# A change to a kernel

A Trainium2 kernel in raw Bass. Each change is traced through the code before it is run; then its result is given, and at the end why.

## The inputs

From the reference program:

~~~python
kernel_name = 'mk_prb_d2_jaxref_r8_1b3f9f'
~~~

The reference program's inputs, by name, type and shape:

~~~text
L0_attn_seq: float32 [4, 256, 256]
L0_attn_w_norm: float32 [256]
L0_attn_w_qkv: float32 [256, 6144]
L0_attn_w_out: float32 [2048, 256]
L0_attn_pm: float32 [2, 32, 16, 64]
L0_ffn_weight: float32 [256, 256]
L0_ffn_bias: float32 [256]
L0_ffn_ln_gamma: float32 [256]
L0_ffn_ln_beta: float32 [256]
L1_attn_w_qkv: float32 [2560, 256]
L1_attn_w_o: float32 [256, 2048]
L1_ffn_w_fc: float32 [1024, 256]
L1_ffn_w_proj: float32 [256, 1024]
~~~

## The kernel

This version passes the check below. Parts that the changes do not touch are left out, as marked.

~~~python
from contextlib import ExitStack
import numpy as np
import concourse.bass as bass
from concourse import mybir
F32 = mybir.dt.float32
F32R = mybir.dt.float32r
BF16 = mybir.dt.bfloat16
ALU = mybir.AluOpType
ACT = mybir.ActivationFunctionType
AX = mybir.AxisListType
P = 128
B, SEQ, DIM = 4, 256, 256
KC = DIM // P
H, DH = 32, 64
HKV = 4
HG = H // HKV
HC = H * DH // P
QKV1 = (H + 2 * HKV) * DH
FF = 4 * DIM
# ... lines 20 to 25 left out
RING = 6
ITS = B * HKV
UNITS = 6
N_UNITS = ITS * UNITS
# ... lines 30 to 46 left out
    return c
ORDER = ([("wq0T", j) for j in range(HC // 2)] + [("yT0", b) for b in range(B)]
# ... lines 49 to 55 stand in the diff
            "out0": "dve", "fcT": "act", "yT1": "dve"}
HI = {u: sum(w in ("qkvT", "yT1") for w, _ in ORDER[:n + 1]) for u, n in UNIT.items()}
def released(engine, n):
    return sum(RELEASES[what] == engine for what, _ in ORDER[:n + 1])
def build(nc, seq, w_qkv0, w_out0, pm, w_ffn0, bias0, w_qkv1, w_o1, w_fc, w_proj, vec, const, out):
    with ExitStack() as ctx:
        def sb(name, shape, dt=F32):
            return ctx.enter_context(nc.sbuf_tensor(name, shape, dt))
        def sem(name):
            return ctx.enter_context(nc.semaphore(name))
        bank = [ctx.enter_context(nc.psum_tensor(f"bank{i}", [P, 512], F32)) for i in range(8)]
# ... lines 67 to 81 left out
        winv = sb("winv", [P, 4])
        neg_magic = sb("neg_magic", [P, 1])
        table_use = sb("table_use", [P, 2])
# ... lines 85 to 89 left out
        def at(name, offset, shape, dt=F32):
            ends[0] = max(ends[0], offset + 4 * int(np.prod(shape[1:])))
            return nc.alloc_sbuf_tensor_at(name, shape, dt, offset=base + offset)
        K = 1024
        y0 = at("y0", 0, [P, B, 2, DIM])
        qkvT = [at(f"qkvT_{w}", 20 * K * i, [P, KC, QKV1], F32R) for i, w in enumerate(("hi", "lo"))]
# ... lines 96 to 98 left out
        woT = [at(f"woT_{w}", 72 * K + 16 * K * i, [P, HC, DIM], F32R) for i, w in enumerate(("hi", "lo"))]
# ... lines 100 to 103 left out
        wout0 = at("wout0", 88 * K, [P, HC, DIM])
        wq0 = at("wq0", 104 * K, [P, KC, H * DH])
# ... lines 106 to 127 stand in the diff
        ffn0T = at("ffn0T", 174 * K, [P, KC, DIM], F32R)
        pmn = at("pmn", 176 * K, [H, 2, 2, 2, DH])
# ... lines 130 to 135 left out
        ld = {n: sem("ld_" + n) for n in ("x", "cst", "vec", "bias", "pm", "ffn0", "wout", "qkv", "o", "fc", "proj", "rope")}
        ld_wq0 = [sem(f"ld_wq0_{i}") for i in range(WQ0_PIECES)]
        s_dve = sem("s_dve")
        filled = sem("filled")
        rel = {"act": sem("rel_act"), "dve": sem("rel_dve")}
# ... lines 141 to 143 left out
        const_done = sem("const_done")
        y0_done, y1_done = sem("y0_done"), sem("y1_done")
        sum_in, sum_out = sem("sum_in"), sem("sum_out")
        tern0, tern_fc, tern_proj = sem("tern0"), sem("tern_fc"), sem("tern_proj")
        lo0_done, y1_last = sem("lo0_done"), sem("y1_last")
        proj_full, proj_copied = sem("proj_full"), sem("proj_copied")
        zeroed, pm_full, blk_done = sem("zeroed"), sem("pm_full"), sem("blk_done")
        gT_done, g_T = sem("gT_done"), sem("g_T")
        g_mm, g_done, m_full, m_done = sem("g_mm"), sem("g_done"), sem("m_full"), sem("m_done")
# ... lines 153 to 159 stand in the diff
        raw_done, rope_done, split_done = sem("raw_done"), sem("rope_done"), sem("split_done")
        turn_landed = [sem(f"turn_landed{i}") for i in range(2)]
        placed = [sem(f"placed{i}") for i in range(2)]
        s_full, s_max, s_exp, t_full, t_hi, t_lo, pv_done = (sem(n) for n in
                                                             ("s_full", "s_max", "s_exp", "t_full", "t_hi", "t_lo", "pv_done"))
        v_hi, v_done, rs_done, s_norm, o_hi, o_done = sem("v_hi"), sem("v_done"), sem("rs_done"), sem("s_norm"), sem("o_hi"), sem("o_done")
# ... lines 166 to 189 stand in the diff
        def has_landed(engine, n):
            engine.wait_ge(placed[n % 2], 16 * sum(moves(m) for m in range(n % 2, n + 1, 2)))
        def rotated(n):
            return 2 * n + 1
        def filled_by(engine, f):
            b, n = PLACE[f]
            engine.wait_ge(full[b], n + 1)
            return bank[b]
# ... lines 198 to 203 stand in the diff
            c, h = ((1, 0), (1, 2), (0, 0), (0, 4), (1, 4), (1, 6))[u]
            return c, 2 if c else 4, h, P * (1 + c)
        def unit_columns(u):
            c, heads, h, _ = unit_heads(u)
            return slice(8 * c + h, 8 * c + h + heads)
        GROUPS = ((0, 1), (2,), (3,), (4, 5))
# ... lines 210 to 219 left out
            return [w[:, j:j + 2, P * c:P * c + P] for w in oT[it % 2]]
        def group_bank():
# ... lines 222 to 238 stand in the diff
        def norm1(engine, b):
            for t in (2 * b, 2 * b + 1):
# ... lines 241 to 244 left out
        def _(sp):
# ... lines 246 to 251 left out
            for i in range(WQ0_PIECES):
                sp.dma_start(wq0[:, :, piece * i:piece * i + piece],
                             wq0_cols[:, :, piece * i:piece * i + piece]).then_inc(ld_wq0[i], 16)
                if i == 0:
                    sp.dma_start(x[:, :, :, :], seq.rearrange("b (p e) d -> p b e d", e=2)).then_inc(ld["x"], 16)
            sp.dma_start(nat_ffn0[:, :, :], w_ffn0.rearrange("(c p) i -> p c i", p=P)).then_inc(ld["ffn0"], 16)
            sp.dma_start(nat_fc[:, :, :], w_fc.rearrange("(c p) n -> p c n", p=P)).then_inc(ld["fc"], 16)
            sp.dma_start(nat_proj[:, :, :], w_proj.rearrange("(c p) n -> p c n", p=P)).then_inc(ld["proj"], 16)
# ... lines 260 to 266 stand in the diff
                sp.wait_ge(raw_done, n + 1)
                if n >= 2:
                    sp.wait_ge(rope_done, rotated(n - 2))
                d = DH // 2
                for at_row in range(0, P, DH):
                    lower, upper = slice(at_row, at_row + d), slice(at_row + d, at_row + DH)
                    sp.dma_start(turned[lower, n % 2, :], raw[upper, n % 2, :]).then_inc(turn_landed[n % 2], 16)
                    sp.dma_start(turned[upper, n % 2, :], raw[lower, n % 2, :]).then_inc(turn_landed[n % 2], 16)
            def place_heads(n):
                what, *which = BLOCKS[n]
# ... lines 277 to 282 stand in the diff
                    b = which[0]
                    if b >= 2:
                        sp.wait_ge(s_full, (b - 1) * HKV * UNITS)
                for w in range(2):
                    for s in range(2):
                        src = split[s][DH * w:DH * w + DH, n % 2, :, :].bitcast(F32)
# ... lines 289 to 306 left out
        def _(act):
            act.dma_start(vecs[:, :, :], vec).then_inc(ld["vec"], 16)
            act.dma_start(m0[2 * H:2 * H + 1, :], bias0.rearrange("(a n) -> a n", a=1)).then_inc(ld["bias"], 16)
            def unit(what, j=0):
                n = UNIT[(what, j)]
                act.wait_ge(filled, n + 1)
                return bank[n % RING]
# ... lines 314 to 316 left out
            for w, blk in enumerate((blk_k, blk_v)):
                own = blk[:, :].rearrange("p (c n) -> p c n", n=68)
# ... lines 319 to 340 left out
            nc.scalar.activation(ffn0T[:, :, :], ps[:, :].rearrange("p (k n) -> p k n", k=KC),
                                 ACT.Identity, bias=neg_magic[:, 0:1]).then_inc(rel["act"], 1)
            def fc_T(j):
                ps = unit("fcT", j)
                nc.scalar.activation(fcT[:, :, 256 * j:256 * j + 256], ps[:, :].rearrange("p (k n) -> p k n", k=KC),
                                     ACT.Identity, bias=neg_magic[:, 0:1]).then_inc(rel["act"], 1)
            act.wait_ge(e_in, 1)
            nc.scalar.activation(small[:, 1, :], small[:, 0, :], ACT.Exp).then_inc(e_out, 1)
# ... lines 349 to 356 stand in the diff
                for k in range(KC):
                    ins = nc.scalar.activation(xT[0][:, k, SEQ * b:SEQ * b + SEQ].rearrange("p (t e) -> p t e", e=2),
                                               ps[:, k, :, :], ACT.Copy)
                ins.then_inc(hi_done, 1)
            for what, j in ORDER[UNIT[("fcT", 2)]:UNIT[("yT1", 2)]]:
                if what == "fcT":
                    fc_T(j)
                elif what == "probT0":
                    ps = unit("probT0")
                    nc.scalar.activation(probT0[0:2 * H, :], ps[0:2 * H, :], ACT.Copy).then_inc(rel["act"], 1)
                elif what == "qkvT":
# ... lines 368 to 382 stand in the diff
                    ins = nc.scalar.activation(ffn_h[t][:, 512 * half:512 * half + 512],
                                               bank[2 * (t % 2) + half][:, :], ACT.Gelu, scale=ffac[:, t, 0:1])
                ins.then_inc(f_gelu, 1)
            def hidden_hi(t, half):
                if 0 <= t < TILES:
                    act.wait_ge(f_T, 2 * t + half + 1)
                    nc.scalar.activation(hT[t % 2][0][:, 4 * half:4 * half + 4, :],
                                         hidden_bank(t, half)[:, :].rearrange("p (k n) -> p k n", k=4),
                                         ACT.Copy).then_inc(f_hi, 1)
            def hidden_y(t):
                act.wait_ge(f_norm, t + 1)
                nc.scalar.activation(ffn_h[t][:, :], ffn_h[t][:, :], ACT.Identity, bias=ffac[:, t, 4:5],
                                     scale=ffac[:, t, 3:4]).then_inc(f_y, 1)
            def proj_hi(j):
# ... lines 397 to 428 stand in the diff
                    act.wait_ge(t_full, n - 2)
                act.wait_ge(s_max, n + 1)
                _, heads, _, wide = unit_heads(u)
# ... lines 432 to 437 left out
            def probs_T(n):
                act.wait_ge(t_full, n + 1)
                if n >= 4:
                    act.wait_ge(pv_done, (n - 4) // UNITS * 4 + GROUP_OF[(n - 4) % UNITS] + 1)
                nc.scalar.activation(probT[0][:, n % 4, :], bank[2 + n % 2][:, :], ACT.Copy).then_inc(t_hi, 1)
# ... lines 443 to 451 stand in the diff
                    probs(n)
# ... lines 453 to 468 stand in the diff
            def root(a, n):
                pool.wait_ge(root_in, n)
                pool.tensor_tensor(a, a, neg_half[:, 0:a.shape[1], 0:a.shape[2]], ALU.pow).then_inc(root_out, 1)
            def own(ins, n):
                ins.then_inc(rope_done, 1)
                pool.wait_ge(rope_done, n)
# ... lines 475 to 484 left out
            def rope_products(n):
                at = C_KC if BLOCKS[n][0] == "k" else C_QC
                cos, sin = (cst[:, a:a + SEQ].rearrange("p (j t) -> p j t", j=1).to_broadcast([P, 2, SEQ]) for a in (at, at + SEQ))
                whole, half, a, z = (t[:, n % 2, :].rearrange("p (j t) -> p j t", j=2) for t in (raw, turned, rope_a, rope_b))
                pool.wait_ge(raw_done, n + 1)
                pool.tensor_tensor(a, whole, cos, ALU.mult)
                pool.wait_ge(turn_landed[n % 2], 64 * (n // 2 + 1))
                own_done(pool.tensor_tensor(z, half, sin, ALU.mult))
            def rope_sums(n):
                if n >= 2:
                    has_landed(pool, n - 2)
                a, z = (t[:, n % 2, :].rearrange("p (j t) -> p j t", j=2) for t in (rope_a, rope_b))
                hi, lo = (t[:, n % 2, :, :] for t in split)
                pool.tensor_tensor(hi, a, z, ALU.add)
                own_done(pool.tensor_tensor(a, a, z, ALU.add))
# ... lines 500 to 513 stand in the diff
        def _(dve):
            count = [0]
# ... lines 516 to 521 left out
            def unit(what, j=0):
                n = UNIT[(what, j)]
                dve.wait_ge(filled, n + 1)
                return bank[n % RING]
# ... lines 526 to 560 left out
            def ternary(w, inverse):
                link(dve.tensor_scalar(w, w, inverse, 1.0, ALU.mult, ALU.min))
                return dve.tensor_scalar(w, w, -1.0, MAGIC, ALU.max, ALU.add)
# ... lines 564 to 605 left out
            dve.tensor_reduce(wsum[:, 2:3], nat_proj[:, :, :], AX.XY, ALU.add, apply_absolute_value=True).then_inc(sum_in, 1)
            dve.wait_ge(m_full, 1)
            dve.tensor_copy(m0[0:2 * H, :], bank[6][0:2 * H, 0:DIM]).then_inc(m_done, 1)
            dve.wait_ge(sum_out, 2)
            link(dve.tensor_scalar(wscale[:, 2:3], bank[7][:, 2:3], 1.0 / (DIM * FF), None, ALU.mult))
            link(dve.tensor_scalar(winv[:, 2:3], wscale[:, 2:3], EPS_BIT, None, ALU.add))
# ... lines 612 to 618 stand in the diff
            def y1_lo(b):
                ps = unit("yT1", b)[:, :].rearrange("p (k e t) -> p k t e", k=KC, e=2)
                dve.wait_ge(hi_done, HI[("yT1", b)])
                for k in range(KC):
                    at = slice(SEQ * b, SEQ * b + SEQ)
                    ins = dve.tensor_tensor(xT[1][:, k, at].rearrange("p (t e) -> p t e", e=2), ps[:, k, :, :],
                                            xT[0][:, k, at].bitcast(F32).rearrange("p (t e) -> p t e", e=2), ALU.subtract)
                ins.then_inc(rel["dve"], 1)
            for j in range(2):
                qkv_lo(j)
            for what, b in ORDER[UNIT[("out0", 0)]:UNIT[("yT1", 2)]]:
# ... lines 630 to 633 left out
                else:
# ... lines 635 to 639 left out
                    own = slice(2 * b, 2 * b + 2)
# ... lines 641 to 652 left out
            def hidden_stats(t):
                dve.wait_ge(f_gelu, t + 1)
                dve.bn_stats(fstat[:, t, 0:6], ffn_h[t][:, 0:512])
                link(dve.bn_stats(fstat[:, t, 6:12], ffn_h[t][:, 512:1024]))
                link(dve.bn_aggr(fmv[:, t, :], fstat[:, t, :]))
                fm, fv = fmv[:, t, 0:1], fmv[:, t, 1:2]
                ask(ffac[:, t, 1:2], fv, EPS_BIT)
                link(dve.reciprocal(ffac[:, t, 2:3], fv))
                link(dve.tensor_tensor(ffac[:, t, 2:3], ffac[:, t, 2:3], fv, ALU.mult))
            def hidden_factors(t):
                dve.wait_ge(root_out, t + B + 3)
                link(dve.tensor_scalar(ffac[:, t, 3:4], ffac[:, t, 1:2], ffac[:, t, 2:3], wscale[:, 2:3], ALU.mult, ALU.mult))
                dve.tensor_scalar(ffac[:, t, 4:5], ffac[:, t, 3:4], fmv[:, t, 0:1], -1.0, ALU.mult, ALU.mult).then_inc(f_norm, 1)
            def hidden_lo(t, half):
                dve.wait_ge(f_hi, 2 * t + half + 1)
                dve.tensor_tensor(hT[t % 2][1][:, 4 * half:4 * half + 4, :], hidden_bank(t, half)[:, :].rearrange("p (k n) -> p k n", k=4),
                                  hT[t % 2][0][:, 4 * half:4 * half + 4, :].bitcast(F32), ALU.subtract).then_inc(f_lo, 1)
            def ffn_add(t):
                dve.wait_ge(f_out, t + 1)
# ... lines 672 to 713 stand in the diff
                dve.tensor_reduce(neg_max[n // UNITS % 2][:, unit_columns(n % UNITS)],
                                  bank[n % 2][:, :].rearrange("p (h k) -> p h k", h=heads),
                                  AX.X, ALU.max, negate=True).then_inc(s_max, 1)
            def normalise(n):
                dve.wait_ge(s_exp, n + 1)
                _, heads, _, wide = unit_heads(n % UNITS)
                own = unit_columns(n % UNITS)
                par = n // UNITS % 2
# ... lines 722 to 726 left out
            def probs_lo(n):
                dve.wait_ge(t_hi, n + 1)
                hi, lo = (w[:, n % 4, :] for w in probT)
                dve.tensor_tensor(lo, bank[2 + n % 2][:, :], hi.bitcast(F32), ALU.subtract).then_inc(t_lo, 1)
            def heads_lo(it, i):
                dve.wait_ge(o_hi, it * 4 + i + 1)
                hi, lo = group_place(it, i)
                dve.tensor_tensor(lo, group_bank(), hi.bitcast(F32), ALU.subtract).then_inc(o_done, 1)
            def add_out(b):
# ... lines 736 to 742 stand in the diff
                    normalise(n - 1)
                if 2 <= n < N_UNITS + 2:
                    probs_lo(n - 2)
# ... lines 746 to 754 stand in the diff
            def ring(what, j=0):
                n = UNIT[(what, j)]
                if n >= RING:
                    engine = RELEASES[ORDER[n - RING][0]]
                    pe.wait_ge(rel[engine], released(engine, n - RING))
                return bank[n % RING]
            def transposes(ps, blocks):
                for j, a in enumerate(blocks):
                    ins = pe.transpose(ps[:, P * j:P * j + P], a, ident)
                return ins
# ... lines 765 to 808 left out
            ins.then_inc(filled, 1)
            pe.wait_ge(ld["wout"], 16)
            for c in range(HC):
                ins = pe.matmul(bank[6][0:2 * H, 0:DIM], blk_v[:, 64 * c:64 * c + 64], wout0[:, c, :],
                                start=c == 0, stop=c == HC - 1)
# ... lines 814 to 820 stand in the diff
                transposes(ps, [nat_fc[:, c, P * k:P * k + P] for k in range(KC) for c in (2 * j, 2 * j + 1)]).then_inc(filled, 1)
            pe.wait_ge(ld["qkv"], 16)
            qkv_T(0)
            pe.wait_ge(sum_in, 2)
            pe.matmul(bank[7][:, 2:3], ones, wsum[:, 2:3], start=True, stop=True).then_inc(sum_out, 1)
# ... lines 826 to 848 left out
            def y1_T(b):
                ps = ring("yT1", b)
                if b < B - 1:
                    pe.wait_ge(y1_done, b + 1)
                else:
                    pe.wait_ge(y1_last, 1)
                transposes(ps, [y1[:, b, e, P * k:P * k + P] for k in range(KC) for e in range(2)]).then_inc(filled, 1)
# ... lines 856 to 862 left out
            def fc(t):
                if t >= 2:
                    pe.wait_ge(f_gelu, t - 1)
                col = SEQ * (t // 2) + t % 2
                for half in range(2):
                    n = 0
                    for k in range(KC):
                        for s in range(2):
                            ins = pe.matmul(bank[2 * (t % 2) + half][:, :], xT[s][:, k, col:col + 2 * P - 1:2],
                                            fcT[:, k, 512 * half:512 * half + 512], start=n == 0, stop=n == 3)
                            n += 1
                ins.then_inc(f_fc, 1)
            def hidden_T(t, half):
                pe.wait_ge(f_y, t + 1)
                if t == ALONE and half == 1:
                    pe.wait_ge(f_gelu, TILES)
                elif t > ALONE:
                    pe.wait_ge(f_lo, 2 * t + half - 1)
                elif t or half:
                    pe.wait_ge(f_lo, 2 * t + half)
                transposes(hidden_bank(t, half), [ffn_h[t][:, P * k:P * k + P] for k in range(4 * half, 4 * half + 4)]).then_inc(f_T, 1)
            def proj(t):
                pe.wait_ge(f_lo, 2 * t + 2)
                if t >= 1:
                    pe.wait_ge(f_add, t)
                n = 0
                for k in range(FF // P):
                    for s in range(2):
                        ins = pe.matmul(bank[5][:, 0:DIM], hT[t % 2][s][:, k, :], projT[:, k, :],
# ... lines 892 to 907 stand in the diff
                if at >= 2:
                    emptied(pe, FILL[at - 2])
# ... lines 910 to 915 stand in the diff
                        for k in range(KC):
                            at = cols + P * j
                            ins = pe.matmul(bank[place][:, SEQ * j:SEQ * j + SEQ], qkvT[w][:, k, at:at + P],
                                            xT[s][:, k, SEQ * b:SEQ * b + SEQ], start=i == 0, stop=i == 5)
                            i += 1
# ... lines 921 to 926 stand in the diff
                    for s, w in W:
                        for k in range(KC):
                            at = SEQ * b + P * c
                            ins = pe.matmul(bank[place][:, 256 * c:256 * c + 256], xT[s][:, k, at:at + P],
# ... lines 931 to 939 stand in the diff
                        project_heads(f, f[1], H * DH)
                    else:
                        project_values(f, f[1])
            pe.wait_ge(rel["act"], released("act", len(ORDER) - 1))
            pe.wait_ge(rel["dve"], released("dve", UNIT[("yT1", 0)]))
            def proj_T(j):
                if j == 0:
                    pe.wait_ge(tern_proj, 1)
                if j < 2:
                    pe.wait_ge(rel["dve"], released("dve", len(ORDER) - 1))
                else:
# ... lines 951 to 986 stand in the diff
                if u == 0 or u == 3:
                    has_landed(pe, BLOCK["q", it, u // 3])
                if u == 0 and g == 0:
                    has_landed(pe, BLOCK["k", b])
# ... lines 991 to 997 stand in the diff
                    for s in range(2):
                        pe.matmul(ps[:, keys * j:keys * j + keys], qT[it % 2][:, h + j, P * c:P * c + P], kT[b % 2][:, g, s, 0:keys],
# ... lines 1000 to 1002 left out
                          skip_group_check=True).then_inc(s_full, 1)
            def prob_T(n):
# ... lines 1005 to 1010 stand in the diff
                units = [it * UNITS + u for u in GROUPS[i]]
                pe.wait_ge(t_lo, units[-1] + 1)
# ... lines 1013 to 1030 left out
            def project_out(it, half):
# ... lines 1032 to 1038 left out
                for e in range(2):
                    for s, w in W:
                        for j in (2 * half, 2 * half + 1):
                            first = g == 0 and half == 0 and e == 0 and (s, w) == (0, 0) and j == 0
                            final = g == HKV - 1 and half == 1 and e == 1 and (s, w) == (0, 1) and j == 3
                            ins = pe.matmul(bank[BANK_OUT][:, DIM * e:DIM * e + DIM], oT[it % 2][s][:, j, e:e + 2 * P - 1:2],
# ... lines 1045 to 1052 stand in the diff
                if 2 <= n < N_UNITS + 2:
                    prob_T(n - 2)
                if group_at(n):
                    heads_out(*group_at(n))
                if n < N_UNITS:
# ... lines 1058 to 1063 stand in the diff
_VECS = ["L0_ffn_ln_gamma", "L0_ffn_ln_beta", "L0_attn_w_norm"]
def kernel(**inputs):
# ... lines 1066 to 1081 left out
~~~

## The check

Each version is built for the chip and then run in the instruction-level simulator with its race detector on. The run must end, and the outputs must be finite and agree with the reference within bounds. A version can fail by a data race, a semaphore race, a deadlock, NaN or inf, wrong values, a read of memory that it has not written, or a refusal by the build. The simulator fills memory that was never written with NaN and refuses most reads of bytes that still belong to an earlier tile. The race detector takes semaphore waits and drains, with what follows from them, as order. Queue order serves between TensorE's matmuls and transposes, except in the row-tile case below; on another engine it does not order a compute instruction's write after an earlier compute instruction's read, whatever the distance. It also counts as data races, when nothing orders them, two engines on one PSUM bank and 32-partition quadrant, reads included; two matmuls from different row tiles of one tiling mode into one bank and quadrant; and two Pool instructions in which different Q7 cores both read or both write the same 16 partitions, the cores being counted from each operand's start partition. A wait on an engine's compute instruction covers its earlier compute instructions. Most reads of SBUF or PSUM bytes last written under another tensor's name are refused, padding included.

## Change 1, to the kernel above

~~~diff
--- before.py
+++ after.py
@@ -49,7 +49,7 @@
          + [("ffn0T", 0), ("score0", 0)] + [("fcT", j) for j in range(FF // 256)]
          + [("qkvT", 0), ("probT0", 0), ("qkvT", 1)]
          + [("out0", 0), ("out0", 1), ("qkvT", 2), ("out0", 2), ("yT1", 0), ("out0", 3), ("yT1", 1), ("yT1", 2), ("yT1", 3)])
-RING_QKV = 3
+RING_QKV = (8, 0, 1)
 assert len(ORDER) % RING == 0
 UNIT = {key: n for n, key in enumerate(ORDER)}
 RELEASES = {"yT0": "act", "ffn0T": "act", "wq0T": "act", "score0": "dve", "qkvT": "dve", "probT0": "act",
@@ -106,22 +106,22 @@
         y1 = at("y1", 104 * K, [P, B, 2, DIM])
         ffn_h = [at(f"ffn_h{t}", k * K, [P, FF]) for t, k in enumerate((104, 112, 108, 116, 128, 132, 112, 116))]
         oT = [[at(f"oT{i}_{w}", k * K + 4 * K * j, [P, 4, SEQ], F32R) for j, w in enumerate(("hi", "lo"))]
-              for i, k in enumerate((112, 64))]
+              for i, k in enumerate((148, 64))]
         nat_qkv = at("nat_qkv", 120 * K, [P, QKV1 // P, DIM])
         qT = [at(f"qT{i}", 120 * K + 8 * K * i, [P, HG, SEQ], F32R) for i in range(2)]
         raw = at("raw", 136 * K, [P, 2, 512])
         hT = [[at(f"hT{i}_{w}", 140 * K + 8 * K * i + 4 * K * j, [P, FF // P, P], F32R) for j, w in enumerate(("hi", "lo"))]
               for i in range(2)]
-        prob = [at(f"prob{i}", 140 * K + 2 * K * i, [P, 512]) for i in range(3)]
-        probT = [at(f"probT_{w}", k * K, [P, 4, 512], F32R) for w, k in (("hi", 104), ("lo", 146))]
+        prob = [at(f"prob{i}", 56 * K + 2 * K * i, [P, 512]) for i in range(3)]
+        probT = [at(f"probT_{w}", k * K, [P, 4, 512], F32R) for w, k in (("hi", 104), ("lo", 112))]
         yT_full = at("yT_full", 156 * K, [P, B, 512])
         split = [at(f"split_{w}", 156 * K + 4 * K * i, [P, 2, 2, SEQ], F32R) for i, w in enumerate(("hi", "lo"))]
         nat_proj = at("nat_proj", 164 * K, [P, 2, FF])
         rope_a = at("rope_a", 164 * K, [P, 2, 512])
         rope_b = at("rope_b", 168 * K, [P, 2, 512])
         nat_fc = at("nat_fc", 180 * K, [P, FF // P, DIM])
-        nat_o = at("nat_o", 172 * K, [P, 2, H * DH])
-        kT = [at(f"kT{i}", k * K, [P, HKV, 2, SEQ], F32R) for i, k in enumerate((172, 56))]
+        nat_o = at("nat_o", 188 * K, [P, 2, H * DH])
+        kT = [at(f"kT{i}", k * K, [P, HKV, 2, SEQ], F32R) for i, k in enumerate((172, 140))]
         turned = at("turned", 180 * K, [P, 2, 512])
         v = [at(f"v{i}", 188 * K + 4 * DH * 33 * i, [P, 33 * DH], F32R) for i in range(2)]
         nat_ffn0 = at("nat_ffn0", 172 * K, [P, 2, DIM])
@@ -153,7 +153,7 @@
         e_in, e_out, prob0 = sem("e_in"), sem("e_out"), sem("prob0")
         f_fac, f_fc, f_gelu, f_norm, f_y, f_T, f_hi, f_lo, f_out, f_add = (
             sem("f_" + n) for n in ("fac", "fc", "gelu", "norm", "y", "T", "hi", "lo", "out", "add"))
-        sh_full, sh_hi, sh_done = sem("sh_full"), sem("sh_hi"), sem("sh_done")
+        sh_hi, sh_done = sem("sh_hi"), sem("sh_done")
         full = {6: sem("full6"), 7: sem("full7")}
         out_full, out_added = sem("out_full"), sem("out_added")
         v_zero = sem("v_zero")
@@ -166,24 +166,30 @@
         stored = sem("stored")
         block = ctx.enter_context(nc.Block())
         BANK_O, BANK_OUT = 4, 5
+        TILES = 8
+        ALONE = 5
+        STEPS = TILES + 4
         def of_batch(it):
             return it // HKV, it % HKV
         def fills_at(it, u):
             b, g = of_batch(it)
             if u == 5 and it + 2 < ITS:
-                return [("q", it + 2, 0)]
+                return [("q", it + 2, 0)] + ([("k", b + 1)] if g == 1 and b + 1 < B else [])
             if u == 0 and it + 1 < ITS:
                 return [("q", it + 1, 1)]
-            if u == 4 and g == 1 and b + 1 < B:
-                return [("k", b + 1)]
             if u == 4 and g == 2 and b + 1 < B:
                 return [("v", b + 1)]
             return []
-        PREPARE_STEPS = {5: [("k", 0)], 6: [("q", 0, 0)], 8: [("v", 0)], 9: [("q", 0, 1)], 11: [("q", 1, 0)]}
-        FILL = ([f for step in sorted(PREPARE_STEPS) for f in PREPARE_STEPS[step]]
+        SPARE_EARLY = {2: [("qkvT", 5)], 3: [("woT", 0)], 4: [("woT", 3)], 5: [("woT", 6), ("woT", 7)]}
+        SPARE_LATE = {0: [("qkvT", 9), ("qkvT", 2)], 1: [("qkvT", 3), ("qkvT", 4)], 2: [("qkvT", 6), ("qkvT", 7), ("k", 0)],
+                      3: [("woT", 1), ("woT", 2)], 4: [("woT", 4), ("woT", 5), ("q", 0, 0)], 5: [("q", 0, 1)], 6: [("v", 0)],
+                      7: [("q", 1, 0)]}
+        SLOTS_AT = {8: (0,), 9: (1,), 10: (2,), 11: (3,)}
+        FILL = ([f for step in range(TILES) for part in (SPARE_EARLY, SPARE_LATE) for f in part.get(step, ())]
                 + [f for it in range(ITS) for u in range(UNITS) for f in fills_at(it, u)])
+        SHADE = {f: n for n, f in enumerate(f for f in FILL if f[0] in ("qkvT", "woT"))}
         PLACE = {f: (6 + n % 2, n // 2) for n, f in enumerate(FILL)}
-        BLOCKS = [f for f in FILL if f[0] != "v"]
+        BLOCKS = [f for f in FILL if f[0] in ("q", "k")]
         BLOCK = {f: n for n, f in enumerate(BLOCKS)}
         def moves(n):
             return 8 if BLOCKS[n][0] == "k" else 4
@@ -198,6 +204,8 @@
         def emptied(engine, f):
             if f[0] == "v":
                 engine.wait_ge(v_done, f[1] + 1)
+            elif f in SHADE:
+                engine.wait_ge(sh_done, SHADE[f] + 1)
             else:
                 engine.wait_ge(raw_done, BLOCK[f] + 1)
         def unit_heads(u):
@@ -222,17 +230,11 @@
             return bank[BANK_O][:, 0:2 * P].rearrange("p (j q) -> p j q", q=P)
         def v_blocks(par):
             return v[par][:, 0:32 * DH].rearrange("p (g c w z d) -> p g c w z d", g=HKV, c=2, w=2, z=2)
-        TILES = 8
-        ALONE = 5
-        STEPS = TILES + 4
-        SHADE = [("qkvT", j) for j in range(RING_QKV, QKV1 // 256)] + [("woT", j) for j in range(HC // 2)]
-        SHADE_EARLY = {2: (4,), 3: (7,), 4: (10,), 5: (13, 14)}
-        SHADE_LATE = {0: (0, 1), 1: (2, 3), 2: (5, 6), 3: (8, 9), 4: (11, 12)}
         def hidden_bank(t, half):
-            return bank[2 if half and t >= ALONE else 4]
-        def shade_places(n):
-            what, j = SHADE[n]
-            src = bank[6 + n % 2][:, :].rearrange("p (k n) -> p k n", k=2)
+            return bank[3 if half and t >= ALONE else 4]
+        def shade_places(f):
+            what, j = f
+            src = bank[PLACE[f][0]][:, :].rearrange("p (k n) -> p k n", k=2)
             if what == "qkvT":
                 return [w[:, :, 256 * j:256 * j + 256] for w in qkvT], src
             return [w[:, 2 * j:2 * j + 2, :] for w in woT], src
@@ -260,7 +262,6 @@
             sp.dma_start(wout0[:, :, :], w_out0.rearrange("(c p) n -> p c n", p=P)).then_inc(ld["wout"], 16)
             sp.dma_start(nat_qkv[:, :, :], w_qkv1.rearrange("(c p) n -> p c n", p=P)).then_inc(ld["qkv"], 16)
             sp.dma_start(cst[:, C_QC:C_ALL], const[:, C_QC:C_ALL]).then_inc(ld["rope"], 16)
-            sp.wait_ge(filled, UNIT[("out0", B - 1)] + 1)
             sp.dma_start(nat_o[:, :, :], w_o1.rearrange("(c p) n -> p c n", p=P)).then_inc(ld["o"], 16)
             rows = out.rearrange("b (p e) d -> p b e d", e=2)
             def turn_halves(n):
@@ -277,6 +278,8 @@
                 sp.wait_ge(split_done, n + 1)
                 if what == "q":
                     it, half = which
+                    if n < 2:
+                        sp.wait_ge(sh_done, len(SHADE))
                     if it >= 2:
                         sp.wait_ge(s_full, (it - 2) * UNITS + 3 * half + 3)
                 else:
@@ -349,8 +352,8 @@
             fc_T(0)
             fc_T(1)
             def qkv_hi(j):
-                ps = unit("qkvT", j)
-                nc.scalar.activation(qkvT[0][:, :, 256 * j:256 * j + 256], ps[:, :].rearrange("p (k n) -> p k n", k=KC),
+                ps, at = unit("qkvT", j), 256 * RING_QKV[j]
+                nc.scalar.activation(qkvT[0][:, :, at:at + 256], ps[:, :].rearrange("p (k n) -> p k n", k=KC),
                                      ACT.Copy).then_inc(hi_done, 1)
             def y1_hi(b):
                 ps = unit("yT1", b)[:, :].rearrange("p (k e t) -> p k t e", k=KC, e=2)
@@ -368,15 +371,18 @@
                     qkv_hi(j)
                 elif what == "yT1":
                     y1_hi(j)
-            def copies(fills):
+            def empty(fills):
                 for f in fills:
-                    if f[0] == "v":
-                        continue
-                    n = BLOCK[f]
-                    ps = filled_by(act, f)
-                    if n >= 2:
-                        act.wait_ge(rope_done, rotated(n - 2))
-                    nc.scalar.activation(raw[:, n % 2, :], ps[:, :], ACT.Copy).then_inc(raw_done, 1)
+                    if f in SHADE:
+                        filled_by(act, f)
+                        (hi, _), src = shade_places(f)
+                        nc.scalar.activation(hi, src, ACT.Copy).then_inc(sh_hi, 1)
+                    elif f[0] != "v":
+                        n = BLOCK[f]
+                        ps = filled_by(act, f)
+                        if n >= 2:
+                            act.wait_ge(rope_done, rotated(n - 2))
+                        nc.scalar.activation(raw[:, n % 2, :], ps[:, :], ACT.Copy).then_inc(raw_done, 1)
             def gelu(t):
                 act.wait_ge(f_fc, t + 1)
                 for half in range(2):
@@ -397,32 +403,6 @@
                 act.wait_ge(proj_full, j + 1)
                 nc.scalar.activation(projT[:, 2 * j:2 * j + 2, :], bank[4 + j % 2][:, :].rearrange("p (k n) -> p k n", k=2),
                                      ACT.Identity, bias=neg_magic[:, 0:1]).then_inc(proj_copied, 1)
-            def shade_hi(units):
-                for n in units:
-                    act.wait_ge(sh_full, n + 1)
-                    (hi, _), src = shade_places(n)
-                    nc.scalar.activation(hi, src, ACT.Copy).then_inc(sh_hi, 1)
-            nc.scalar.activation(table_use[:, 0:1], neg_magic[:, :], ACT.Gelu)
-            act.wait_ge(f_fac, 1)
-            for step in range(STEPS):
-                hidden_hi(step - 3, 0)
-                if 0 <= step - 2 < TILES:
-                    hidden_y(step - 2)
-                copies(PREPARE_STEPS.get(step - 1, ()))
-                shade_hi(SHADE_EARLY.get(step, ()))
-                if step == 2:
-                    proj_hi(0)
-                    proj_hi(1)
-                hidden_hi(step - 3, 1)
-                if step < TILES:
-                    gelu(step)
-                if step == 1:
-                    y1_hi(2)
-                    y1_hi(3)
-                if step == 2:
-                    proj_hi(2)
-                    proj_hi(3)
-                shade_hi(SHADE_LATE.get(step, ()))
             def probs(n):
                 it, u = n // UNITS, n % UNITS
                 if n >= 3:
@@ -443,9 +423,7 @@
             def heads_hi(it, i):
                 act.wait_ge(pv_done, it * 4 + i + 1)
                 nc.scalar.activation(group_place(it, i)[0], group_bank(), ACT.Copy).then_inc(o_hi, 1)
-            copies(PREPARE_STEPS.get(STEPS - 1, ()))
-            nc.scalar.activation(table_use[:, 1:2], neg_magic[:, :], ACT.Exp)
-            for n in range(N_UNITS + 3):
+            def slot(n):
                 if 2 <= n < N_UNITS + 2:
                     probs_T(n - 2)
                 if n < N_UNITS:
@@ -453,16 +431,39 @@
                 if group_at(n):
                     heads_hi(*group_at(n))
                 if n < N_UNITS:
-                    copies(fills_at(n // UNITS, n % UNITS))
+                    empty(fills_at(n // UNITS, n % UNITS))
+            nc.scalar.activation(table_use[:, 0:1], neg_magic[:, :], ACT.Gelu)
+            act.wait_ge(f_fac, 1)
+            for step in range(STEPS):
+                hidden_hi(step - 3, 0)
+                if 0 <= step - 2 < TILES:
+                    hidden_y(step - 2)
+                empty(SPARE_EARLY.get(step, ()))
+                if step == 2:
+                    proj_hi(0)
+                    proj_hi(1)
+                hidden_hi(step - 3, 1)
+                if step < TILES:
+                    gelu(step)
+                if step == TILES - 1:
+                    nc.scalar.activation(table_use[:, 1:2], neg_magic[:, :], ACT.Exp)
+                if step == 1:
+                    y1_hi(2)
+                    y1_hi(3)
+                if step == 2:
+                    proj_hi(2)
+                    proj_hi(3)
+                empty(SPARE_LATE.get(step, ()))
+                for n in SLOTS_AT.get(step, ()):
+                    slot(n)
+            for n in range(sum(map(len, SLOTS_AT.values())), N_UNITS + 3):
+                slot(n)
         @block.gpsimd
         def _(pool):
             pool.memset(blk_k[:, :], 0.0).then_inc(zeroed, 1)
             pool.memset(blk_v[:, :], 0.0).then_inc(zeroed, 1)
             pool.wait_ge(zeroed, 2)
             pool.memset(probT0[2 * H:2 * H + 1, :], 1.0).then_inc(zeroed, 1)
-            pool.wait_ge(zeroed, 3)
-            for par in range(2):
-                pool.memset(v[par][:, :].bitcast(F32), 0.0).then_inc(v_zero, 1)
             pool.wait_ge(zeroed, 3)
             pool.memset(neg_half[:, :, :], -0.5).then_inc(zeroed, 1)
             pool.wait_ge(zeroed, 4)
@@ -500,14 +501,27 @@
                 pool.tensor_tensor(lo, a, hi.bitcast(F32), ALU.subtract).then_inc(split_done, 1)
             def tile_root(t):
                 root(ffac[:, t:t + 1, 1:2], t + B + 3)
-            for t in range(TILES - 2):
+            def zero_values(par):
+                pool.wait_ge(sh_done, len(SHADE))
+                own = v[par][:, :].rearrange("p (n d) -> p n d", d=DH)[:, 0:33:2, :]
+                pool.memset(own.bitcast(F32), 0.0).then_inc(v_zero, 1)
+            for t in range(3):
                 tile_root(t)
             pool.wait_ge(ld["rope"], 16)
             rope_products(0)
-            tile_root(TILES - 2)
+            tile_root(3)
             rope_sums(0)
-            tile_root(TILES - 1)
-            for n in range(1, len(BLOCKS)):
+            tile_root(4)
+            rope_products(1)
+            tile_root(5)
+            rope_sums(1)
+            tile_root(6)
+            zero_values(0)
+            rope_products(2)
+            tile_root(7)
+            rope_sums(2)
+            zero_values(1)
+            for n in range(3, len(BLOCKS)):
                 rope_products(n)
                 rope_sums(n)
         @block.vector
@@ -612,7 +626,7 @@
             link(dve.reciprocal(winv[:, 2:3], winv[:, 2:3]))
             def qkv_lo(j):
                 ps = unit("qkvT", j)
-                at = slice(256 * j, 256 * j + 256)
+                at = slice(256 * RING_QKV[j], 256 * RING_QKV[j] + 256)
                 dve.wait_ge(hi_done, HI[("qkvT", j)])
                 dve.tensor_tensor(qkvT[1][:, :, at], ps[:, :].rearrange("p (k n) -> p k n", k=KC),
                                   qkvT[0][:, :, at].bitcast(F32), ALU.subtract).then_inc(rel["dve"], 1)
@@ -672,42 +686,21 @@
                 dve.tensor_tensor(x[:, t // 2, t % 2, :], x[:, t // 2, t % 2, :], bank[5][:, 0:DIM],
                                   ALU.add).then_inc(f_add, 1)
             def values(b):
-                if b == 0:
-                    dve.wait_ge(v_zero, 2)
+                if b < 2:
+                    dve.wait_ge(v_zero, b + 1)
                 val = filled_by(dve, ("v", b))[:, :].rearrange("p (c g d) -> p c g d", c=2, g=HKV)
                 hi, lo = (v_blocks(b % 2)[:, :, :, w, 1, :].rearrange("p g c d -> p c g d") for w in range(2))
                 dve.tensor_copy(hi, val).then_inc(v_hi, 1)
                 dve.wait_ge(v_hi, b + 1)
                 dve.tensor_tensor(lo, val, hi.bitcast(F32), ALU.subtract).then_inc(v_done, 1)
-            def new_values(fills):
-                for what, *which in fills:
-                    if what == "v":
-                        values(*which)
-            def shade_lo(units):
-                for n in units:
-                    dve.wait_ge(sh_hi, n + 1)
-                    (hi, lo), src = shade_places(n)
-                    dve.tensor_tensor(lo, src, hi.bitcast(F32), ALU.subtract).then_inc(sh_done, 1)
-            for step in range(STEPS):
-                t = step - 3
-                if 0 <= t < TILES:
-                    hidden_lo(t, 0)
-                if 1 <= step <= TILES:
-                    hidden_stats(step - 1)
-                if step == 0:
-                    ternary(nat_proj[:, :, :], winv[:, 2:3]).then_inc(tern_proj, 1)
-                if step == 1:
-                    y1_lo(2)
-                    y1_lo(3)
-                shade_lo(SHADE_EARLY.get(step, ()))
-                new_values(PREPARE_STEPS.get(step - 1, ()))
-                if 0 <= t < TILES:
-                    hidden_lo(t, 1)
-                if 1 <= step <= TILES:
-                    hidden_factors(step - 1)
-                if t >= 1:
-                    ffn_add(t - 1)
-                shade_lo(SHADE_LATE.get(step, ()))
+            def empty(fills):
+                for f in fills:
+                    if f in SHADE:
+                        dve.wait_ge(sh_hi, SHADE[f] + 1)
+                        (hi, lo), src = shade_places(f)
+                        dve.tensor_tensor(lo, src, hi.bitcast(F32), ALU.subtract).then_inc(sh_done, 1)
+                    elif f[0] == "v":
+                        values(f[1])
             def maxima(n):
                 dve.wait_ge(s_full, n + 1)
                 _, heads, _, _ = unit_heads(n % UNITS)
@@ -736,7 +729,7 @@
                 dve.wait_ge(out_full, b + 1)
                 dst = x[:, b, :, :]
                 dve.tensor_tensor(dst, dst, bank[BANK_OUT][:, :].rearrange("p (e n) -> p e n", e=2), ALU.add).then_inc(out_added, 1)
-            for n in range(N_UNITS + 3):
+            def slot(n):
                 if n < N_UNITS:
                     maxima(n)
                 if 1 <= n < N_UNITS + 1:
@@ -746,9 +739,32 @@
                 if group_at(n):
                     heads_lo(*group_at(n))
                 if n < N_UNITS:
-                    new_values(fills_at(n // UNITS, n % UNITS))
+                    empty(fills_at(n // UNITS, n % UNITS))
                 if n % (HKV * UNITS) == UNITS - 1 and n >= HKV * UNITS:
                     add_out(n // (HKV * UNITS) - 1)
+            for step in range(STEPS):
+                t = step - 3
+                if 0 <= t < TILES:
+                    hidden_lo(t, 0)
+                if 1 <= step <= TILES:
+                    hidden_stats(step - 1)
+                if step == 0:
+                    ternary(nat_proj[:, :, :], winv[:, 2:3]).then_inc(tern_proj, 1)
+                if step == 1:
+                    y1_lo(2)
+                    y1_lo(3)
+                empty(SPARE_EARLY.get(step, ()))
+                if 0 <= t < TILES:
+                    hidden_lo(t, 1)
+                if 1 <= step <= TILES:
+                    hidden_factors(step - 1)
+                if t >= 1:
+                    ffn_add(t - 1)
+                empty(SPARE_LATE.get(step, ()))
+                for n in SLOTS_AT.get(step, ()):
+                    slot(n)
+            for n in range(sum(map(len, SLOTS_AT.values())), N_UNITS + 3):
+                slot(n)
             add_out(B - 1)
         @block.tensor
         def _(pe):
@@ -814,7 +830,8 @@
             ins.then_inc(m_full, 1)
             def qkv_T(j):
                 ps = ring("qkvT", j)
-                transposes(ps, [nat_qkv[:, c, P * k:P * k + P] for k in range(KC) for c in (2 * j, 2 * j + 1)]).then_inc(filled, 1)
+                transposes(ps, [nat_qkv[:, c, P * k:P * k + P] for k in range(KC)
+                                 for c in (2 * RING_QKV[j], 2 * RING_QKV[j] + 1)]).then_inc(filled, 1)
             for j in range(FF // 256):
                 ps = ring("fcT", j)
                 pe.wait_ge(tern_fc, 1)
@@ -892,16 +909,6 @@
                                         start=n == 0, stop=n == 2 * FF // P - 1)
                         n += 1
                 ins.then_inc(f_out, 1)
-            def shade_T(n):
-                if n >= 2:
-                    pe.wait_ge(sh_done, n - 1)
-                what, j = SHADE[n]
-                if what == "qkvT":
-                    blocks = [nat_qkv[:, c, P * k:P * k + P] for k in range(KC) for c in (2 * j, 2 * j + 1)]
-                else:
-                    pe.wait_ge(ld["o"], 16)
-                    blocks = [nat_o[:, k, P * c:P * c + P] for c in (2 * j, 2 * j + 1) for k in range(2)]
-                transposes(bank[6 + n % 2], blocks).then_inc(sh_full, 1)
             W = [(0, 0), (1, 0), (0, 1)]
             def next_place(f):
                 at = FILL.index(f)
@@ -910,6 +917,8 @@
                 return PLACE[f][0]
             def project_heads(f, b, cols):
                 place = next_place(f)
+                if f == ("q", 1, 0):
+                    pe.wait_ge(sh_done, len(SHADE))
                 for j in range(2):
                     i = 0
                     for s, w in W:
@@ -921,6 +930,8 @@
                 ins.then_inc(full[place], 1)
             def project_values(f, b):
                 place = next_place(f)
+                if b == 0:
+                    pe.wait_ge(sh_done, len(SHADE))
                 cols = (H + HKV) * DH
                 for c in range(2):
                     i = 0
@@ -931,9 +942,20 @@
                                             qkvT[w][:, k, cols:cols + HKV * DH], start=i == 0, stop=i == 5)
                             i += 1
                 ins.then_inc(full[place], 1)
+            def shade_T(f):
+                place = next_place(f)
+                what, j = f
+                if what == "qkvT":
+                    blocks = [nat_qkv[:, c, P * k:P * k + P] for k in range(KC) for c in (2 * j, 2 * j + 1)]
+                else:
+                    pe.wait_ge(ld["o"], 16)
+                    blocks = [nat_o[:, k, P * c:P * c + P] for c in (2 * j, 2 * j + 1) for k in range(2)]
+                transposes(bank[place], blocks).then_inc(full[place], 1)
             def fill(fills):
                 for f in fills:
-                    if f[0] == "q":
+                    if f in SHADE:
+                        shade_T(f)
+                    elif f[0] == "q":
                         b, g = of_batch(f[1])
                         project_heads(f, b, HG * DH * g + 4 * DH * f[2])
                     elif f[0] == "k":
@@ -951,36 +973,6 @@
                     pe.wait_ge(proj_copied, j - 1)
                 transposes(bank[4 + j % 2], [nat_proj[:, k, P * c:P * c + P] for c in (2 * j, 2 * j + 1)
                                              for k in range(2)]).then_inc(proj_full, 1)
-            for step in range(STEPS):
-                t = step - 3
-                if step == 1:
-                    pe.wait_ge(rel["dve"], released("dve", UNIT[("yT1", 1)]))
-                if t == 0:
-                    pe.wait_ge(proj_copied, FF // 256)
-                if 0 <= t < TILES:
-                    hidden_T(t, 0)
-                if step < TILES:
-                    fc(step)
-                for n in SHADE_EARLY.get(step, ()):
-                    shade_T(n)
-                if step == 2:
-                    proj_T(0)
-                    proj_T(1)
-                if 0 <= t < TILES:
-                    hidden_T(t, 1)
-                if t >= 1:
-                    proj(t - 1)
-                if step == 1:
-                    y1_T(2)
-                    y1_T(3)
-                if step == 2:
-                    proj_T(2)
-                    proj_T(3)
-                for n in SHADE_LATE.get(step, ()):
-                    shade_T(n)
-                if step == min(PREPARE_STEPS):
-                    pe.wait_ge(sh_done, len(SHADE))
-                fill(PREPARE_STEPS.get(step, ()))
             def scores(n):
                 it, u = n // UNITS, n % UNITS
                 b, g = of_batch(it)
@@ -991,7 +983,7 @@
                 if n >= 2:
                     pe.wait_ge(s_exp, n - 1)
                 elif n == 0:
-                    pe.wait_ge(f_gelu, TILES)
+                    pe.wait_ge(f_gelu, TILES - 1)
                 ps = bank[n % 2]
                 c, heads, h, keys = unit_heads(u)
                 for j in range(heads):
@@ -1005,6 +997,10 @@
                 pe.wait_ge(s_norm, n + 1)
                 if n >= 2:
                     pe.wait_ge(t_lo, n - 1)
+                elif n == 0:
+                    pe.wait_ge(f_gelu, TILES)
+                else:
+                    pe.wait_ge(f_lo, 2 * TILES)
                 transposes(bank[2 + n % 2], [prob[n % 3][:, P * j:P * j + P] for j in range(4)]).then_inc(t_full, 1)
             def heads_out(it, i):
                 b, g = of_batch(it)
@@ -1045,8 +1041,7 @@
                                             woT[w][:, 4 * g + j, :], start=first, stop=final, skip_group_check=True)
                 if g == HKV - 1 and half == 1:
                     ins.then_inc(out_full, 1)
-            pe.wait_ge(const_done, 1)
-            for n in range(N_UNITS + 3):
+            def slot(n):
                 it, u = n // UNITS, n % UNITS
                 if n < N_UNITS:
                     scores(n)
@@ -1058,6 +1053,36 @@
                     fill(fills_at(it, u))
                 if it and u in (1, 3):
                     project_out(it - 1, u // 3)
+            pe.wait_ge(const_done, 1)
+            for step in range(STEPS):
+                t = step - 3
+                if step == 1:
+                    pe.wait_ge(rel["dve"], released("dve", UNIT[("yT1", 1)]))
+                if t == 0:
+                    pe.wait_ge(proj_copied, FF // 256)
+                if 0 <= t < TILES:
+                    hidden_T(t, 0)
+                if step < TILES:
+                    fc(step)
+                fill(SPARE_EARLY.get(step, ()))
+                if step == 2:
+                    proj_T(0)
+                    proj_T(1)
+                if 0 <= t < TILES:
+                    hidden_T(t, 1)
+                if t >= 1:
+                    proj(t - 1)
+                if step == 1:
+                    y1_T(2)
+                    y1_T(3)
+                if step == 2:
+                    proj_T(2)
+                    proj_T(3)
+                fill(SPARE_LATE.get(step, ()))
+                for n in SLOTS_AT.get(step, ()):
+                    slot(n)
+            for n in range(sum(map(len, SLOTS_AT.values())), N_UNITS + 3):
+                slot(n)
             project_out(ITS - 1, 1)
 _INS = ["L0_attn_seq", "L0_attn_w_qkv", "L0_attn_w_out", "L0_attn_pm", "L0_ffn_weight", "L0_ffn_bias",
         "L1_attn_w_qkv", "L1_attn_w_o", "L1_ffn_w_fc", "L1_ffn_w_proj"]
~~~

### Trace

1. The hunks, in diff order.
 - `RING_QKV` becomes `(8, 0, 1)`.
 - Moves: `oT0` to 148K, `prob` to 56K, `probT_lo` to 112K, `nat_o` to 188K, `kT1` to 140K.
 - `sh_full` goes; shading now uses `full[6]` and `full[7]`.
 - `FILL`, `PLACE`, `SHADE`, `BLOCKS`, `SPARE_EARLY`, `SPARE_LATE` and `SLOTS_AT` are rebuilt.
 - `emptied` gains a `sh_done` case, and `hidden_bank` uses bank 3.
 - SP loses the wait before the `nat_o` load and gains a `sh_done` wait in `place_heads`.
 - ACT, DVE and PE merge copies, shading and values into `empty`/`fill`. Slots 0 to 3 run inside steps 8 to 11.
 - Pool drops the early memsets of `v`, adds `zero_values`, and interleaves roots with rope work.
 - DVE `values(b)` waits `v_zero >= b + 1`.
 - PE waits change in `scores`, `prob_T`, `project_heads` and `project_values`.

2. `FILL` worked out: qkvT 9, 2, 3, 4, 5, 6, 7, k0, woT 0, 1, 2, 3, 4, 5, q(0,0), woT 6, 7, q(0,1), v0, q(1,0). Index parity gives the bank: k0 is index 7 (bank 7), q(0,0) is 14 (bank 6), v0 is 18 (bank 6), q(1,0) is 19 (bank 7). SHADE holds 15 entries, in issue order on PE, ACT and DVE. Each fill waits for the one two earlier: woT 1 (9) waits `raw_done >= 1` for k0, and woT 7 (16) waits `raw_done >= 2` for q(0,0). Both copies stand earlier on ACT. The banks close.

3. Which weights does each projection need? k0 takes columns 2048 to 2303, unit 8. q(0,0) takes unit 0 and q(0,1) unit 1. These are the three ring units, covered by the `rel["dve"]` wait before the steps. v0 takes unit 9 and q(1,0) unit 2; both carry `pe.wait_ge(sh_done, len(SHADE))`. Closed.

4. Memory near 188K: `nat_o` is 2 x 2048 x 4 = 16 KiB, 188K to 204K, and `nat_fc` ends at 188K. The two `v` buffers cover 188K to 204.5K. The old `v` was zeroed at the start and had to stay zero until layer 1, so nothing else lived there. `zero_values` waits for all 15 `sh_done`, after every `nat_o` transpose. It clears blocks 0, 2, ..., 32; `values` writes the odd (z = 1) blocks. No unwritten block remains.

5. `q(1,0)` goes into the first four heads of `qT1`, 128K to 132K, if heads are placed by `half` (the placement lines are left out). That is `ffn_h[4]`. PE issues `hidden_T(4, ...)` in step 7 before the late fill of q(1,0), whose `full` increment covers it. q(1,1) would take 132K to 136K, `ffn_h[5]`, filled at slot 0 in step 8 after `hidden_T(5, ...)`. `q(0,0)` overlays chunks 0 to 7 of `nat_qkv`, and SP waits `sh_done` 15. `ffn_h[4]` and `ffn_h[5]` overlay chunks 8 to 15 (units 4 to 7), transposed by step 2, before gelu(4). Closed as far as printed.

6. `oT0` at 148K to 156K is `hT1`. Its last reader is `proj(7)` in step 11, before slot 3 on PE; the head output of units 0 and 1 needs `t_lo >= 2`, and unit 1 is transposed only in slot 3. `probT_lo` at 112K to 120K covers `ffn_h[6]` and `ffn_h[7]`; `probs_lo(0)` follows `prob_T(0)` in slot 2 of step 10, after `hidden_T(7, ...)`. `prob` at 56K is first written after `s_full`, behind fc(7). Bank 3 for `hidden_T(5, 1)` is guarded by `f_gelu >= TILES`, and `prob_T(1)` by `f_lo >= 16`. Closed.

7. `rope_a` and `rope_b` overlay `nat_proj`. k0 is filled late in step 2, after `proj_T(3)`, and Pool waits `raw_done >= 1`. Closed. Ring unit 8 now writes `qkvT` at 8K and 18K earlier than before; any layer 0 tenants of that space would be in left-out lines, so nothing is claimed.

8. Does the new Pool order fit the DVE order? Pool runs root 0, 1, 2, products(0), root 3, sums(0), root 4, products(1), root 5, sums(1), root 6, `zero_values(0)`. DVE calls `hidden_stats(step - 1)`, and each one `ask`s for its root. Root 3 is asked in step 4, root 5 in step 6, and root 6 in step 7. The middle trips work: products(1) needs `raw_done >= 2`, which ACT gives late in step 4, before root 5 is needed in step 6.

9. DVE step 6 by hand: `hidden_lo(3, 0)`, `hidden_stats(5)`, `hidden_lo(3, 1)`, `hidden_factors(5)` (waits `root_out >= 12`, which Pool gives), `ffn_add(2)`, then `empty(SPARE_LATE.get(6))`. That list is `[("v", 0)]`, so `values(0)` runs `dve.wait_ge(v_zero, b + 1)`, that is `v_zero >= 1`.

10. Who raises `v_zero`? The old early loop with `.then_inc(v_zero, 1)` is removed; the printed increment is now in `zero_values`. Pool reaches `zero_values(0)` only after `tile_root(6)`, whose first act is `pool.wait_ge(root_in, n)` with n = 6 + 4 + 3 = 13.

11. Could `root_in` reach 13 earlier? `ask` itself is left out. Yet `hidden_factors(t)` waits `root_out >= t + B + 3`, the same count, and Pool's pow works in place on `ffac[:, t, 1:2]`, which `hidden_stats(t)` prepares. Count 13 therefore belongs to the request in `hidden_stats(6)`, DVE step 7. DVE cannot reach step 7 past the wait in step 6.

12. The cycle: DVE in step 6 waits for `v_zero` 1; Pool stands at root 6 waiting for `root_in` 13; that increment follows the DVE wait in DVE's own stream. No other engine increments either in the printed lines. ACT and PE then starve on `f_norm` and `v_done`. In the old code `v_zero` came at the start of Pool's stream, with no such dependence.

13. Does anything stop the run before? Up to step 6 the moved buffers and banks close in steps 2 to 7, save any left-out tenants under `qkvT`. The later overlaps at 128K, 148K and 112K are never reached. The cycle does not depend on timing, so it ranks first: the forecast is that the run stops in DVE step 6, `values(0)` and `tile_root(6)` waiting on each other.

Verdict before the run: it deadlocks (chance of passing: 3 in 100).

### Result

The version deadlocked.

~~~text
DeadlockException: Deadlock detected!
simulate(): machine quiescent with 22 timeline(s) still parked — deadlock:
  core 0 I-163: parked on SemWait { wait: SyncWait { sync_type: semaphore, id: 166, ant_name: Some("raw_done"), wait_mode: sem_ge_imm, wait_value: Some(4), wait_reg: None }, receive_overhead_ns: 0 }
  core 0 I-1797: parked on SemWait { wait: SyncWait { sync_type: semaphore, id: 123, ant_name: Some("root_in"), wait_mode: sem_ge_imm, wait_value: Some(13), wait_reg: None }, receive_overhead_ns: 35 }
  core 0 I-2514: parked on SemWait { wait: SyncWait { sync_type: semaphore, id: 165, ant_name: Some("v_zero"), wait_mode: sem_ge_imm, wait_value: Some(1), wait_reg: None }, receive_overhead_ns: 11 }
  core 0 I-4086: parked on SemWait { wait: SyncWait { sync_type: semaphore, id: 156, ant_name: Some("f_lo"), wait_mode: sem_ge_imm, wait_value: Some(9), wait_reg: None }, receive_overhead_ns: 29 }
[cut]
~~~

## Trying a fix

Step 12's cycle is what the cut message shows: Pool is parked in `tile_root(6)` on `root_in` 13, DVE in `values(0)` on `v_zero` 1. Pool must zero `v[0]` before root 6. Moving that call keeps `("v", 0)` in step 6; no other printed `v_zero` wait closes such a cycle.

~~~diff
--- before.py
+++ after.py
@@ -516,6 +516,6 @@
             tile_root(5)
             rope_sums(1)
+            zero_values(0)
             tile_root(6)
-            zero_values(0)
             rope_products(2)
             tile_root(7)
~~~

DVE posts the fifteenth `sh_done` in step 5, and Pool's `rope_sums(1)` needs only blocks 0 and 1, so `v_zero` 1 no longer depends on DVE step 7. Root 7 still follows `rope_products(2)`, whose `raw_done` 3 comes from ACT step 5. The order closes. The main risk is a fault hidden behind step 6: the moved buffers at 56K, 112K, 128K and 148K meet left-out tenants and waits for the first time. Chance of passing: 74 in 100.

The patched version passed the check.

The run confirms that zeroing `v[0]` ahead of root 6 opens the cycle, and that nothing hidden behind step 6 fails the check; the patched version was not run on a chip. It cures the fault, and gives up only the chance to answer root 6 before that memset.

"Pool must zero `v[0]` before root 6" holds only while `("v", 0)` stays in step 6. The forecast lists 128K among "moved buffers", but `qT1` stood there before.

## Why change 1 failed

The deciding rule comes from the code: each engine passes its waits in its own order, so two engines that each put their wait ahead of the other's increment both stop. Before the change both memsets of `v` stood near the start of Pool's stream, ahead of every root. A chip would hang too (not run); the Trainium skill's page on debugging hangs lists unsatisfiable semaphore waits as a cause.

The trace in hindsight. The forecast was right, with the real cause. Steps 9 to 12 decided it.

Step 5 is false in "`q(0,0)` overlays chunks 0 to 7": with the placement it assumes, four heads take 4 KiB, chunks 0 to 3; all of `qT0` takes 0 to 7.

Step 12 is false in "starve on `f_norm` and `v_done`": PE waits `f_lo` 9 in `hidden_T(4, 1)`, and ACT likely `f_T` 10 in `hidden_hi(4, 1)`, since `f_norm` 6 was given in DVE step 6.

Steps 5, 6, 7 and 11 rested partly on left-out lines; in step 6 these are the tenants at 56K and `group_at`. The message settles step 11. The pass of the patched version closes step 7's doubt about `qkvT` and the overlaps of steps 5 and 6 for the simulator's check only. No run showed a second fault.

To carry over. When an instruction whose increment another engine waits for moves behind further waits of its own engine, check that none of those waits needs, directly or through a third engine, an increment that stands behind the other engine's wait.
